# A change to a kernel

A Trainium2 kernel in raw Bass. Each change is traced through the code before it is run; then its result is given, and at the end why.

## The inputs

From the reference program:

~~~python
kernel_name = 'mk_gnn_preln_d2_gnn_r16_3212a0'
~~~

The reference program's inputs, by name, type and shape:

~~~text
x: float32 [6250, 16]
src: int32 [206250]
dst: int32 [206250]
edge_attr_16: float32 [206250, 16]
edge_type_230: int32 [206250]
L0_gnn_rel_weight: float32 [230, 16, 16]
L0_gnn_loop_weight: float32 [16, 16]
L0_gnn_rel_emb: float32 [230, 16]
L1_gnn_W_msg: float32 [16, 256]
L1_gnn_b_msg: float32 [256]
L1_gnn_W_attn: float32 [16, 256]
L1_gnn_b_attn: float32 [256]
~~~

## The kernel

This version passes the check below. Parts that the changes do not touch are left out, as marked.

~~~python
from contextlib import ExitStack
import concourse.bass as bass
from concourse import mybir
F32 = mybir.dt.float32
BF16 = mybir.dt.bfloat16
I32 = mybir.dt.int32
I16 = mybir.dt.int16
U32 = mybir.dt.uint32
ALU = mybir.AluOpType
ACT = mybir.ActivationFunctionType
AX = mybir.AxisListType
ds = bass.ds
N, D, E, R = 6250, 16, 206250, 230
PN = 125
C = N // PN
GP = 128
GC = -(-N // GP)
LASTP = N - (GC - 1) * GP
IO = D * D
BLK = 6
NBW = 8
S = BLK * NBW
MINB = 3
HALF = BLK // 2
NHW, MINH = 2 * NBW, 2 * MINB
NV = 128
# ... lines 27 to 29 left out
NW = 9 * WCH
KE = 6 * D + 4
HI, MID, LO = 0, 3 * D, 5 * D
# ... lines 33 to 35 left out
ROW = 110
NROW = E // ROW
# ... lines 38 to 43 stand in the diff
EPS = 1e-6
MIN_NORM = 1e-10
# ... lines 46 to 52 stand in the diff
            return ctx.enter_context(nc.sbuf_tensor(name, shape, dt))
        def sem(name):
            return ctx.enter_context(nc.semaphore(name))
        arena = sb("arena", [128, 2 * S * IO])
        def at(off, n, p=PN, dt=F32):
            v = arena[0:p, off:off + n]
            return v if dt is F32 else v.bitcast(dt)
# ... lines 60 to 70 left out
        src_sb = at(17300, EPP, dt=I32)
        htan6 = at(18960, C * KT // 2).bitcast(BF16).rearrange("p (c j k) -> p c j k", j=6, k=D + 1)
        winint, winpos = at(o, WCH, GC, I32), at(o + WCH, WCH, GC)
# ... lines 74 to 79 stand in the diff
            return at(o + NROW + (C + 1) * ROW + i * C * D, GC * D, GP).rearrange("p (c d) -> p c d", d=D)
# ... lines 81 to 87 stand in the diff
        tabtmp = stage[0:1, 4608:4608 + NW // 2].bitcast(I16)
        wraw, wres = stage[0:D + 1, 11100:11100 + 2 * IO], stage[0:D + 1, 11612:11612 + 2 * IO]
# ... lines 90 to 97 left out
        sl = work[0:GP, S * D:S * D + 6 * S].rearrange("p (j s) -> p j s", s=S)
        macc = work[0:GP, 0:BLK * IO].rearrange("p (s c) -> p s c", c=IO)
# ... lines 100 to 116 stand in the diff
        h2 = gtmp(4)
        lamsum = sb("lamsum", [GP, GC + 1])
        tabs = sb("tabs", [128, NW], I16)
        ident = sb("ident", [128, 128])
        identb = sb("identb", [128, 128], BF16)
        tri = sb("tri", [PN, PN])
        ones = sb("ones", [GP, GP])
# ... lines 124 to 130 stand in the diff
        iotaf = sb("iotaf", [GP, NV])
        firsts = sb("firsts", [PN, RPP])
        cnt = sb("cnt", [PN, C + 1])
        rowi = sb("rowi", [PN, C + 1], I32)
        start0 = sb("start0", [PN, C + 1])
        key = sb("key", [PN, C])
# ... lines 137 to 142 stand in the diff
        nrm = sb("nrm", [GP, 8, C])
        bstf = sb("bstf", [GP, 2])
        bst = sb("bst", [GP, 2], I32)
        rem = sb("rem", [GP, 2])
        keep = sb("keep", [GP, 2])
        keepbig = sb("keepbig", [GP, 2])
        blkidx = sb("blkidx", [GP, 2, S], I32)
# ... lines 150 to 161 stand in the diff
        psW = ctx.enter_context(nc.psum_tensor("psW", [128, 2, 1024], F32))
        psS = ctx.enter_context(nc.psum_tensor("psS", [128, 512], F32))
# ... lines 164 to 176 stand in the diff
        tgath, hgath = (m["tg0"], m["tg1"]), (m["hg0"], m["hg1"])
        block = ctx.enter_context(nc.Block())
        def bc(v, n):
            return v.unsqueeze(len(v.shape)).to_broadcast(list(v.shape) + [n])
# ... lines 181 to 183 left out
        def window(eng, k):
            v = eng.value_load(tabgn[:, ds(k, 1)], min_val=0, max_val=GC * NHW + NHW - 1)
            return v // NHW, v % NHW + 1
# ... lines 187 to 189 left out
        def _(sp):
            sp.dma_start(rec[:, :, 0:D], x.rearrange("(p c) d -> p c d", p=PN)).then_inc(m["x_in"], 16)
            sp.dma_start(dst_sb, dst.rearrange("(p e) -> p e", p=PN)).then_inc(m["dst_in"], 16)
            sp.wait_ge(m["wzero"], 1)
            sp.dma_start(relW[0:D, 0:RO].rearrange("i (r o) -> i r o", o=D), relw.rearrange("r i o -> i r o")).then_inc(m["relw_in"], 16)
            sp.dma_start(relW[D:D + 1, 0:RO], relemb.rearrange("(a r) o -> a (r o)", a=1)).then_inc(m["relw_in"], 16)
# ... lines 196 to 202 stand in the diff
            sp.wait_ge(m["rsplit"], 1)
            for j, part in enumerate((0, 1, 2, 0, 1, 0)):
                sp.dma_start(relW6[j * (D + 1):(j + 1) * (D + 1), :], rparts[:, part, :]).then_inc(m["relw6_in"], 16)
# ... lines 206 to 213 stand in the diff
                    sp.wait_ge(m["tbl_sb"], t * 8 + (4 * j + 4 + 2))
# ... lines 215 to 230 stand in the diff
            pool.memset(tri[:], 1.0).then_inc(m["init"], 1)
# ... lines 232 to 238 left out
            pool.wait_ge(m["firsts_ready"], 1)
            pool.dma_start(first_d.rearrange("(p c) -> p c", p=PN), firsts[:]).then_inc(m["firsts_dram"], 16)
# ... lines 241 to 243 left out
            for c in range(C + 1):
                pool.indirect_dma_start(out=dstblk[:, c, :], out_offset=None, in_=dst.rearrange("(r w) -> r w", w=ROW),
                                        in_offset=bass.IndirectOffsetOnAxis(ap=rowi[:, c:c + 1].bitcast(U32), axis=0)).then_inc(m["rows_in"], 16)
# ... lines 247 to 249 left out
            for c in range(C):
                pool.indirect_dma_start(out=info_d, out_offset=bass.IndirectOffsetOnAxis(ap=ranki[:, c:c + 1].bitcast(U32), axis=0),
                                        in_=rec[:, c, :], in_offset=None).then_inc(m["info_dram"], 16)
# ... lines 253 to 255 left out
            for a in (0, full // 2):
                pool.dma_start(info[:, a:a + full // 2, :],
                               info_d[a * GP:(a + full // 2) * GP, :].rearrange("(g p) w -> p g w", p=GP)).then_inc(m["info_in"], 16)
            pool.dma_start(info[0:LASTP, full, :], info_d[full * GP:N, :]).then_inc(m["info_in"], 16)
            pool.wait_ge(m["win_ready"], 16)
            pairs = pool.value_load(npair[0:1, 0:1], min_val=(GC + 1) // 2, max_val=NW // 2 - 2)
# ... lines 262 to 268 stand in the diff
            def pair_block(w, q):
                pool.wait_ge(m["bst_ready"], w + 1)
                pool.sem_inc(m["passed"], 1)
                pool.indirect_dma_start(out=blkidx[:, q, :], out_offset=None, in_=pairp_d.rearrange("(e a) -> e a", a=1),
                                        in_offset=bass.IndirectOffsetOnAxis(ap=bst[:, q:q + 1].bitcast(U32), axis=0)).then_inc(m["blk_in"], 16)
            def gather(rows, idx, q, b, n, done):
                for s in range(b * n, (b + 1) * n):
                    pool.indirect_dma_start(out=gath[:, q, s, :], out_offset=None, in_=rows,
                                            in_offset=bass.IndirectOffsetOnAxis(ap=idx[:, q, s:s + 1].bitcast(U32), axis=0)).then_inc(done[q], 16)
            pair_block(0, 0)
            with pool.Fori(0, pairs) as i:
                for q in range(2):
                    k = 2 * i + q
                    _, nh = window(pool, k)
                    pool.wait_ge(m["blk_in"], 16 * k + 16)
                    pool.wait_ge(m["l0_math"], k + 1)
                    pool.sem_inc(m["passed"], 1)
                    for b in range(MINH):
                        gather(table_d, blkidx, q, b, HALF, tgath)
                    if q:
                        pool.wait_ge(tgath[0], pool.snap(cum[0]) * (16 * HALF))
                        pool.sem_inc(m["passed"], 1)
                    else:
                        with pool.If(i > 0):
                            pool.wait_ge(tgath[1], pool.snap(cum[1]) * (16 * HALF))
                            pool.sem_inc(m["passed"], 1)
                    pair_block(k + 1, 1 - q)
                    for b in range(MINH, NHW):
                        with pool.If(nh > b):
                            gather(table_d, blkidx, q, b, HALF, tgath)
                    pool.reg_add(cum[q], cum[q], nh)
# ... lines 300 to 327 stand in the diff
                w = pool.snap(sent)
                pool.wait_ge(m["fin"], w + 1)
                pool.sem_inc(m["passed"], 1)
                with pool.If(w > 0):
                    pool.wait_ge(m["out_done"], w * 16)
                    pool.sem_inc(m["passed"], 1)
# ... lines 334 to 360 stand in the diff
        @block.tensor
        def _(pe):
# ... lines 363 to 389 left out
            nc.tensor.matmul(psS[0:PN, NV:2 * NV], tri[:], ncls, start=True, stop=True).then_inc(m["cls_ps"], 1)
# ... lines 391 to 397 left out
            pairs, nstep = steps(pe)
# ... lines 399 to 406 left out
            cumb, nhp = pe.alloc_register("cumBp"), pe.alloc_register("nhPrev")
# ... lines 408 to 414 stand in the diff
                    for j in range(8):
                        last = nc.tensor.transpose(psTb[0:KE, t % 3, j, 0:GP], efs[:, 8 * t + j, :], identb[0:GP, 0:GP])
                    last.then_inc(m["efT_ps"], 1)
# ... lines 418 to 423 left out
            def exp_sums(q, h):
                for s in range(h * HALF, (h + 1) * HALF):
                    nc.tensor.matmul(psS[0:GP, 0:IO], ident[0:GP, 0:GP], score[:, q, s, :], start=False, stop=False)
            def prod_sums(h):
# ... lines 428 to 434 stand in the diff
                for q in range(2):
                    k = 2 * i + q
                    _, nh = window(pe, k)
                    nb = blocks(nh)
                    tb, prev = pe.snap(cumb), pe.snap(nhp)
                    pe.wait_ge(m["efT_sb"], k * (S // 8) + (S // 8 + 3))
                    for h in range(NHW):
# ... lines 442 to 445 left out
                                weights(0, q, h, tb * 4)
# ... lines 447 to 457 stand in the diff
                            if h < MINH:
# ... lines 459 to 471 left out
            prev = pe.snap(nhp)
# ... lines 473 to 479 stand in the diff
            nc.scalar.activation(nrm[0:PN, 1, :], nrm[0:PN, 0, :], ACT.Sqrt).then_inc(m["std_ready"], 1)
# ... lines 481 to 483 left out
            nc.scalar.copy(rparts[:, 0, :], relW).then_inc(m["rhi_done"], 1)
            act.wait_ge(m["rres_done"], 1)
            nc.scalar.copy(rparts[:, 1, :], relW).then_inc(m["rmid_done"], 1)
# ... lines 487 to 494 left out
                        act.sem_inc(m["passed"], 1)
# ... lines 496 to 510 left out
            pairs = act.value_load(npair[0:1, 0:1], min_val=(GC + 1) // 2, max_val=NW // 2 - 2)
            with act.Fori(0, pairs) as i:
                for q in range(2):
# ... lines 514 to 517 left out
                    nc.scalar.activation(sl[:, 3, :], sl[:, 2, :], ACT.Tanh, scale=SQC).then_inc(m["th_ready"], 1)
# ... lines 519 to 522 left out
            act.wait_ge(m["hnorm"], 3)
# ... lines 524 to 552 stand in the diff
                        nc.scalar.activation(v, v, ACT.Exp).then_inc(m["exp_done"], 1)
                    with act.If(nh % 2 > 0):
                        act.wait_ge(m["sub_done"], tb + nb)
                        v = score[:, q, ds((nh - 1) // 2 * BLK, HALF), :]
                        nc.scalar.activation(v, v, ACT.Exp).then_inc(m["exp_done"], 1)
                    act.reg_add(cumb, cumb, nb)
        @block.vector
# ... lines 560 to 566 stand in the diff
            V.memset(urow[:, 0:IO], -BIG)
# ... lines 568 to 582 left out
            def tt(o, a, b, op):
                V.tensor_tensor(o, a, b, op)
                V.drain()
            def ts(o, a, s1, s2, op0, op1=None):
                if op1 is None:
                    V.tensor_scalar(o, a, s1, None, op0)
                else:
                    V.tensor_scalar(o, a, s1, s2, op0, op1)
                V.drain()
# ... lines 592 to 604 left out
            V.tensor_copy(firsts[:], dst_sb.rearrange("p (r w) -> p r w", w=ROW)[:, :, 0]).then_inc(m["firsts_ready"], 1)
# ... lines 606 to 630 left out
            V.tensor_tensor(relW, relW, rparts[:, 0, :], ALU.subtract)
# ... lines 632 to 637 stand in the diff
            V.tensor_copy(nodeid[:], nodei[:])
            V.tensor_copy(iotaf[:], iotai[:])
            V.drain()
            dve.wait_ge(m["firstrow_in"], 16)
# ... lines 642 to 645 left out
            ts(cnt[:], cnt[:], -1.0, 0.0, ALU.add, ALU.max)
# ... lines 647 to 652 stand in the diff
            V.drain()
# ... lines 654 to 725 left out
            V.tensor_copy(nidx[:, 0:GC - 1], info[:, 0:GC - 1, 2 * D + 2])
# ... lines 727 to 732 stand in the diff
            ts(col[:, 5:6], col[:, 5:6], -float(GC), None, ALU.add)
# ... lines 734 to 737 left out
            pairs, nstep = steps(dve)
# ... lines 739 to 759 left out
            deg = info[:, :, 2 * D + 1]
            def window_start(w, q, done):
                g, _ = window(dve, w)
                n = tabs[0:GP, ds(w, 1)]
                V.scalar_tensor_tensor(bstf[:, q:q + 1], n, float(S), start[:, ds(g, 1)], ALU.mult, ALU.add)
                V.scalar_tensor_tensor(rem[:, q:q + 1], n, -float(S), deg[:, ds(g, 1)], ALU.mult, ALU.add)
                V.tensor_scalar(keep[:, q:q + 1], n, 1.0, None, ALU.min)
                V.drain()
                V.tensor_scalar(keepbig[:, q:q + 1], keep[:, q:q + 1], -1.0, 2.0 * BIG, ALU.add, ALU.mult)
                V.tensor_scalar(bst[:, q:q + 1], bstf[:, q:q + 1], float(E), None, ALU.min)
                V.drain().then_inc(done, 1)
# ... lines 771 to 776 stand in the diff
                    k = 2 * i + q
                    G = gath[:, q, :, :]
                    g, nh = window(dve, k)
                    dve.reg_add(cum[q], cum[q], nh)
                    V.tensor_scalar(valid[:, q, :], iotaf[:, 0:S], rem[:, q:q + 1], None, ALU.is_lt)
                    if q:
                        dve.wait_ge(m["blk_in"], 16 * k)
                        dve.sem_inc(m["passed"], 1)
# ... lines 785 to 787 left out
                            dve.sem_inc(m["passed"], 1)
# ... lines 789 to 810 left out
                    V.tensor_tensor(numer[:, ds(g, 1), :].rearrange("p a d -> p (a d)"),
# ... lines 812 to 821 stand in the diff
            V.tensor_scalar(nrm[:, 0, 0:GC], deg[:, 0:GC], 1.0, None, ALU.max).then_inc(m["hnorm"], 1)
# ... lines 823 to 863 left out
            norm_relu(h2, xnew[:, 0:GC, :], gtmp(3), nrm[:, :, 0:GC], m["hnorm"], m["hnorm_out"], 3)
# ... lines 865 to 923 stand in the diff
                        hb = gath[:, q, ds(b * BLK + HALF * s, HALF), :]
                        V.tensor_tensor(dst_ap.rearrange("p s (i o) -> p s i o", o=D),
                                        psW[0:GP, s, 0:HALF * IO].rearrange("p (s i o) -> p s i o", i=D, o=D),
                                        bc(hb, D), ALU.mult).then_inc(m["w_free"], free)
# ... lines 928 to 930 left out
                        V.drain()
# ... lines 932 to 938 stand in the diff
                    with dve.If(odd > 0):
# ... lines 940 to 962 stand in the diff
                        for s in range(halves):
# ... lines 964 to 968 left out
                        V.tensor_tensor(pr, pr, blk.rearrange("p s c -> p (s c)"), ALU.mult).then_inc(m["q_ready"], 1)
# ... lines 970 to 972 left out
                        messages(last, 1)
# ... lines 974 to 981 stand in the diff
    import numpy as _np
# ... lines 983 to 991 left out
    scratch = [nc.dram_tensor(n, s, t, kind="Internal").ap() for n, s, t in (
# ... lines 993 to 997 left out
~~~

## The check

Each version is built for the chip and then run in the instruction-level simulator with its race detector on. The run must end, and the outputs must be finite and agree with the reference within bounds. A version can fail by a data race, a semaphore race, a deadlock, NaN or inf, wrong values, a read of memory that it has not written, or a refusal by the build. The simulator fills memory that was never written with NaN and refuses most reads of bytes that still belong to an earlier tile.

## Change 1, to the kernel above

~~~diff
--- before.py
+++ after.py
@@ -38,6 +38,9 @@
 RPP = NROW // PN
 EPP = E // PN
 INFO = 2 * D + 4
+ERP = E // PN
+ECH = 50
+CHR = ERP // ECH
 BIG = 2.0 ** 120
 CURV = 0.01
 SQC = 0.1
@@ -46,7 +49,8 @@
 BALL = 1e-5
 LN_EPS = 1e-5
 def build(nc, x, src, dst, efeat, etype, relw, loopw, relemb, wmsg, bmsg, wattn, battn, out, scratch):
-    table_d, srcp_d, pairp_d, efp_d, h2_d, first_d, info_d = scratch
+    table_d, srcp_d, pairp_d, _, h2_d, first_d, info_d = scratch
+    ef6_d = nc.dram_tensor("ef6", ((E + S) * KE,), BF16, kind="Internal").ap()
     ctx = ExitStack()
     with ctx:
         def sb(name, shape, dt=F32):
@@ -74,6 +78,9 @@
         winhot, winrel = at(o + 2 * WCH, WCH, GC), at(o + 3 * WCH, WCH, GC)
         lhs = at(21200, 3 * GP, GC).rearrange("p (j n) -> p j n", j=3)
         rec = at(22700, C * INFO).rearrange("p (c w) -> p c w", w=INFO)
+        efc = at(0, 2 * CHR * D).rearrange("p (q r d) -> p q r d", q=2, d=D)
+        efres = at(2 * CHR * D, CHR * D).rearrange("p (r d) -> p r d", d=D)
+        ef6 = at(3 * CHR * D, CHR * KE).bitcast(BF16).rearrange("p (q r k) -> p q r k", q=2, k=KE)
         def tmp(i):
             return at(o + NROW + (C + 1) * ROW + i * C * D, C * D).rearrange("p (c d) -> p c d", d=D)
         def gtmp(i):
@@ -81,7 +88,8 @@
         stage = sb("stage", [128, RING * BLK * IO + S * KE // 2 + S * GP])
         prod = stage[0:GP, 0:RING * BLK * IO]
         o2 = RING * BLK * IO
-        efs = stage[0:GP, o2:o2 + S * KE // 2].bitcast(BF16).rearrange("p (s k) -> p s k", k=KE)
+        efrow = stage[0:GP, o2:o2 + S * KE // 2].bitcast(BF16)
+        efs = efrow.rearrange("p (s k) -> p s k", k=KE)
         o2 += S * KE // 2
         efT = stage[0:KE, o2:o2 + S * GP].bitcast(BF16).rearrange("k (q s n) -> k q s n", q=2, n=GP)
         tabgn = stage[127:128, o2:o2 + NW // 2].bitcast(I16)
@@ -100,17 +108,14 @@
         def col256(j, n=1):
             return work[0:GP, BLK * IO + j * IO:BLK * IO + (j + n) * IO]
         mold, ratio = col256(0), col256(1)
-        mred = ratio
-        total = col256(2, 2).rearrange("p (a c) -> p a c", a=2)
-        mnew = col256(4, 2).rearrange("p (q c) -> p q c", q=2)
-        diff = col256(6, 2).rearrange("p (q c) -> p q c", q=2)
+        total = col256(2, 2)
+        mnew, diff = col256(4), col256(5)
         cfac = col256(8, 2).rearrange("p (q c) -> p q c", q=2)
         gath = sb("gath", [GP, 2, S, D])
         efraw = sb("efraw", [GP, 2, max(S * D, EPP // 2)])
         et_sb = efraw[0:PN, :, :].rearrange("p q n -> p (q n)")[:, 0:EPP].bitcast(I32)
         pair_sb = et_sb
-        efin = efraw[:, 0, 0:S * D].rearrange("p (s d) -> p s d", d=D)
-        efres = efraw[:, 1, 0:S * D].rearrange("p (s d) -> p s d", d=D)
+        carry = efraw[:, 0, 0:2 * IO]
         wst = sb("wst", [KE, 2 * IO], BF16)
         info = sb("info", [GP, GC + 1, INFO])
         xnew = sb("xnew", [GP, GC + 1, D])
@@ -124,7 +129,7 @@
         zero = sb("zero", [1, 512], BF16)
         urow = sb("urow", [1, 2 * IO], BF16)
         pad1 = sb("pad1", [1, D])
-        padrow = gath[0:1, 0, :, :].rearrange("p s d -> p (s d)")
+        padrow = gath[0:1, :, :, :].rearrange("p q s d -> p (q s d)")
         nodei = sb("nodei", [PN, C + 1], I32)
         nodeid = sb("nodeid", [PN, C + 1])
         iotai = sb("iotai", [GP, NV], I32)
@@ -137,6 +142,7 @@
         rank = sb("rank", [PN, C])
         ranki = sb("ranki", [PN, C], I32)
         nidx = sb("nidx", [GP, GC + 1], I32)
+        nidx1 = sb("nidx1", [GP, GC + 1], I32)
         col = sb("col", [GC, 8])
         npairf = sb("npairf", [GP, 1])
         npair = sb("npair", [GP, 1], I32)
@@ -150,12 +156,15 @@
         hidx = sb("hidx", [GP, 2, S], I32)
         valid = sb("valid", [GP, 2, S])
         wv = work[0:GP, 0:2 * WCH].rearrange("p (a n) -> p a n", a=2)
-        valid2 = sb("valid2", [GP, S])
+        winst = sb("winst", [GP, 2, 2])
+        winno = sb("winno", [GP, 2])
+        ebst = sb("ebst", [GP, 2], I32)
+        erem = sb("erem", [GP, 2])
+        ekeep = sb("ekeep", [GP, 2])
+        ekeepbig = sb("ekeepbig", [GP, 2])
         npad = sb("npad", [GP, 1])
         lsum = sb("lsum", [GP, 1])
         nsum = sb("nsum", [GP, D])
-        gx = sb("gx", [GP, 2, D + 1])
-        gid = sb("gid", [GP, 2], I32)
         orow = sb("orow", [GP, 2, D])
         oidx = sb("oidx", [GP, 2], I32)
         ft = sb("ft", [GP, D])
@@ -164,13 +173,13 @@
         psT = ctx.enter_context(nc.psum_tensor("psT", [128, 12, 128], F32))
         psTb = psT[:, :, :].rearrange("p a n -> p (a n)").bitcast(BF16).rearrange("p (t s n) -> p t s n", t=3, n=128)
         names = ("x_in dst_in edges_in relw_in wts_in wzero pads_ready const var_ready std_ready htan_ready hT_ps hT_sb "
-                 "tbl_ps tbl_sb tbl_out0 tbl_out1 firsts_ready firsts_dram firstrow_in rows_ready rows_in "
-                 "cls_ready cls_ps pair_ready pair_out srcp_out efp_out pad_out "
+                 "srcp_ready tbl_ps tbl_sb tbl_out0 tbl_out1 firsts_ready firsts_dram firstrow_in rows_ready rows_in "
+                 "cls_ready cls_ps pair_ready pair_out srcp_out pad_out efc_in0 efc_in1 ef6_split ef6_out0 ef6_out1 "
                  "loop_ready rhi_done rres_done rmid_done rsplit relw6_in rec_ready info_dram info_in deg_T plan_col plan_ps "
                  "win_ready win_hot win_ps "
                  "passed tab_ready wraw_in wsplit win_iota loop_n loop_t "
                  "bst_ready blk_in tg0 tg1 l0_math n2_ready th_ready hnorm hnorm_out h2_ready h2_out "
-                 "bst1_ready src_in ef_in idx_ready hi_done res_done mid_done lo_done valid_in "
+                 "keep_ready src_in ef_in valid_in mold_ready tot_done carry_done "
                  "hg0 hg1 h_free efT_ps efT_sb w_ready w_free d_ready c_ready "
                  "sub_done exp_done q_ready q_free sum_done sum_read fin out_done init").split()
         m = {n: sem("s_" + n) for n in names}
@@ -196,7 +205,6 @@
             sp.dma_start(relW[0:D, RO:RO + D], loopw).then_inc(m["relw_in"], 16)
             sp.dma_start(src_sb, src.rearrange("(p e) -> p e", p=PN)).then_inc(m["edges_in"], 16)
             sp.dma_start(et_sb, etype.rearrange("(p e) -> p e", p=PN)).then_inc(m["edges_in"], 16)
-            sp.dma_start(srcp_d[0:E].rearrange("(a b) -> a b", b=250), src.rearrange("(a b) -> a b", b=250)).then_inc(m["srcp_out"], 16)
             for j, (wt, bias) in enumerate(((wattn, battn), (wmsg, bmsg))):
                 sp.dma_start(wraw[0:D, j * IO:(j + 1) * IO], wt).then_inc(m["wraw_in"], 16)
                 sp.dma_start(wraw[D:D + 1, j * IO:(j + 1) * IO], bias.rearrange("(a c) -> a c", a=1)).then_inc(m["wraw_in"], 16)
@@ -206,8 +214,12 @@
             sp.wait_ge(m["pads_ready"], 1)
             sp.dma_start(srcp_d[E:E + S].rearrange("(a b) -> a b", a=1), padrow[:, 0:S].bitcast(I32)).then_inc(m["pad_out"], 16)
             sp.dma_start(pairp_d[E:E + S].rearrange("(a b) -> a b", a=1), padrow[:, 0:S].bitcast(I32)).then_inc(m["pad_out"], 16)
-            sp.dma_start(efp_d[E * D:(E + S) * D].rearrange("(a b) -> a b", a=1), padrow).then_inc(m["pad_out"], 16)
-            sp.dma_start(h2_d[N:N + 1, :], pad1[:]).then_inc(m["pad_out"], 16)
+            for a in range(2):
+                sp.dma_start(ef6_d[E * KE + a * (S * KE // 2):E * KE + (a + 1) * (S * KE // 2)].rearrange("(a b) -> a b", a=1),
+                             padrow[:, 0:S * KE // 4].bitcast(BF16)).then_inc(m["pad_out"], 16)
+            sp.dma_start(h2_d[0:1, :], pad1[:]).then_inc(m["pad_out"], 16)
+            sp.wait_ge(m["srcp_ready"], 1)
+            sp.dma_start(srcp_d[0:E].rearrange("(p e) -> p e", p=PN), src_sb).then_inc(m["srcp_out"], 16)
             rows = table_d.rearrange("(p c r) d -> p c (r d)", p=PN, c=C)
             with sp.Fori(0, C // 2) as t:
                 for j in range(2):
@@ -215,16 +227,34 @@
                     for a, b in ((0, 112), (112, PN)):
                         sp.dma_start(rows[a:b, ds(2 * t + j, 1), :].rearrange("p a n -> p (a n)"),
                                      tbl[a:b, j, :]).then_inc(m[f"tbl_out{j}"], 16)
-            sp.dma_start(efp_d[0:E * D].rearrange("(a b) -> a b", b=1375),
-                         efeat.rearrange("e d -> (e d)").rearrange("(a b) -> a b", b=1375)).then_inc(m["efp_out"], 16)
             sp.wait_ge(m["wsplit"], 1)
             for j, part in enumerate((0, 1, 2, 0, 1, 0)):
                 sp.dma_start(wst[j * D:(j + 1) * D, :], wparts[0:D, part, :]).then_inc(m["wts_in"], 16)
             for part in range(3):
                 sp.dma_start(wst[6 * D + part:6 * D + part + 1, :], wparts[D:D + 1, part, :]).then_inc(m["wts_in"], 16)
             sp.dma_start(wst[KE - 1:KE, :], urow[:]).then_inc(m["wts_in"], 16)
-            sp.wait_ge(m["efp_out"], 16)
             sp.wait_ge(m["wts_in"], 16 * 10)
+            sp.wait_ge(m["tbl_out0"], 2 * 16 * (C // 2))
+            sp.wait_ge(m["tbl_out1"], 2 * 16 * (C // 2))
+            efrows = efeat.rearrange("(p c r) d -> p c (r d)", p=PN, c=ECH)
+            ef6rows = ef6_d[0:E * KE].rearrange("(p c n) -> p c n", p=PN, c=ECH)
+            def chunk_in(c, j):
+                sp.dma_start(efc[:, j, :, :].rearrange("p r d -> p (r d)"), efrows[:, c, :]).then_inc(m[f"efc_in{j}"], 16)
+            for j in range(2):
+                chunk_in(j, j)
+            def chunk_out(rows, j):
+                sp.dma_start(rows, ef6[:, j, :, :].rearrange("p r k -> p (r k)")).then_inc(m[f"ef6_out{j}"], 16)
+            with sp.Fori(0, ECH // 2 - 1) as t:
+                for j in range(2):
+                    sp.wait_ge(m["ef6_split"], t * 2 + (j + 1))
+                    chunk_out(ef6rows[:, ds(2 * t + j, 1), :].rearrange("p a n -> p (a n)"), j)
+                    sp.dma_start(efc[:, j, :, :].rearrange("p r d -> p (r d)"),
+                                 efrows[:, ds(2 * t + (j + 2), 1), :].rearrange("p a n -> p (a n)")).then_inc(m[f"efc_in{j}"], 16)
+            for j in range(2):
+                sp.wait_ge(m["ef6_split"], ECH - 1 + j)
+                chunk_out(ef6rows[:, ECH - 2 + j, :], j)
+            for j in range(2):
+                sp.wait_ge(m[f"ef6_out{j}"], 16 * (ECH // 2))
         @block.gpsimd
         def _(pool):
             pool.memset(ident[:], 0.0).then_inc(m["init"], 1)
@@ -262,7 +292,7 @@
             pool.wait_ge(m["tbl_out0"], 2 * 16 * (C // 2))
             pool.wait_ge(m["tbl_out1"], 2 * 16 * (C // 2))
             pool.wait_ge(m["pair_out"], 16)
-            pool.wait_ge(m["pad_out"], 16 * 4)
+            pool.wait_ge(m["pad_out"], 16 * 5)
             cum = [pool.alloc_register("cumP0"), pool.alloc_register("cumP1")]
             for r in cum:
                 pool.reg_mov(r, 0)
@@ -300,28 +330,51 @@
             pool.wait_ge(m["blk_in"], pairs * 32 + 16)
             pool.sem_inc(m["passed"], 1)
             pool.wait_ge(m["srcp_out"], 16)
-            pool.wait_ge(m["efp_out"], 16)
-            def edge_block(w, q, first=False):
-                pool.wait_ge(m["bst1_ready"], w + 1)
-                if not first:
-                    pool.wait_ge(m["res_done"], w)
-                pool.sem_inc(m["passed"], 1)
-                off = bass.IndirectOffsetOnAxis(ap=bst[:, q:q + 1].bitcast(U32), axis=0)
+            pool.wait_ge(m["ef6_out0"], 16 * (ECH // 2))
+            pool.wait_ge(m["ef6_out1"], 16 * (ECH // 2))
+            G = nc.gpsimd
+            def edge_start(w, q):
+                g, _ = window(pool, w)
+                G.tensor_copy(winst[:, q, :].unsqueeze(1), info[:, ds(g, 1), 2 * D:2 * D + 2])
+                G.tensor_copy(winno[:, q:q + 1], tabs[0:GP, ds(w, 1)])
+                G.drain()
+                G.tensor_scalar(erem[:, q:q + 1], winno[:, q:q + 1], -float(S), winst[:, q, 1:2], ALU.mult, ALU.add)
+                G.tensor_scalar(winst[:, q, 0:1], winno[:, q:q + 1], float(S), winst[:, q, 0:1], ALU.mult, ALU.add)
+                G.tensor_scalar(ekeep[:, q:q + 1], winno[:, q:q + 1], 1.0, None, ALU.min)
+                G.drain()
+                G.tensor_scalar(ekeepbig[:, q:q + 1], ekeep[:, q:q + 1], -1.0, 2.0 * BIG, ALU.add, ALU.mult)
+                G.tensor_scalar(ebst[:, q:q + 1], winst[:, q, 0:1], float(E), None, ALU.min)
+                G.drain().then_inc(m["keep_ready"], 1)
+            def src_block(q):
                 pool.indirect_dma_start(out=blkidx[:, q, :], out_offset=None, in_=srcp_d.rearrange("(e a) -> e a", a=1),
-                                        in_offset=off).then_inc(m["src_in"], 16)
-                pool.indirect_dma_start(out=efraw[:, 0, 0:S * D], out_offset=None, in_=efp_d.rearrange("(e d) -> e d", d=D),
-                                        in_offset=off).then_inc(m["ef_in"], 16)
-            edge_block(0, 0, first=True)
+                                        in_offset=bass.IndirectOffsetOnAxis(ap=ebst[:, q:q + 1].bitcast(U32), axis=0)).then_inc(m["src_in"], 16)
+            def edge_rows(q):
+                pool.indirect_dma_start(out=efrow, out_offset=None, in_=ef6_d.rearrange("(e k) -> e k", k=KE),
+                                        in_offset=bass.IndirectOffsetOnAxis(ap=ebst[:, q:q + 1].bitcast(U32), axis=0)).then_inc(m["ef_in"], 16)
+            def edge_ids(w, q):
+                pool.wait_ge(m["src_in"], 16 * w + 16)
+                G.tensor_scalar(valid[:, q, :], iotaf[:, 0:S], erem[:, q:q + 1], None, ALU.is_lt)
+                G.drain()
+                G.tensor_tensor(hidx[:, q, :], blkidx[:, q, :], valid[:, q, :], ALU.mult)
+                G.drain()
+            def edge_valid(w, q):
+                pool.wait_ge(m["ef_in"], 16 * w + 16)
+                G.tensor_scalar(efs[:, :, KE - 1], iotaf[:, 0:S], erem[:, q:q + 1], None, ALU.is_ge)
+                G.drain().then_inc(m["valid_in"], 1)
+            def carry_over(w, q):
+                pool.wait_ge(m["tot_done"], w + 1)
+                pool.wait_ge(m["c_ready"], w + 1)
+                G.tensor_tensor(carry.rearrange("p (a c) -> p a c", a=2), total.rearrange("p (a c) -> p a c", a=2),
+                                cfac[:, q, :].unsqueeze(1).to_broadcast([GP, 2, IO]), ALU.mult).then_inc(m["carry_done"], 1)
+            edge_start(0, 0)
+            src_block(0)
+            edge_rows(0)
             pool.wait_ge(m["h2_ready"], 1)
             for c in range(GC):
-                pool.indirect_dma_start(out=h2_d, out_offset=bass.IndirectOffsetOnAxis(ap=nidx[:, c:c + 1].bitcast(U32), axis=0),
-                                        in_=h2[:, c, :], in_offset=None, bounds_check=N - 1, oob_is_err=False).then_inc(m["h2_out"], 16)
-            def residue(w):
-                pool.wait_ge(m["hi_done"], w + 1)
-                nc.gpsimd.tensor_tensor(efres, efin, efs[:, :, HI:HI + D], ALU.subtract).then_inc(m["res_done"], 1)
-            def last_part(w):
-                pool.wait_ge(m["mid_done"], w + 1)
-                nc.gpsimd.tensor_tensor(efs[:, :, LO:LO + D], efres, efs[:, :, MID:MID + D], ALU.subtract).then_inc(m["lo_done"], 1)
+                pool.indirect_dma_start(out=h2_d, out_offset=bass.IndirectOffsetOnAxis(ap=nidx1[:, c:c + 1].bitcast(U32), axis=0),
+                                        in_=h2[:, c, :], in_offset=None, bounds_check=N, oob_is_err=False).then_inc(m["h2_out"], 16)
+            edge_ids(0, 0)
+            edge_valid(0, 0)
             sent = pool.alloc_register("sent")
             pool.reg_mov(sent, 0)
             def scatter(q):
@@ -334,27 +387,50 @@
                 pool.indirect_dma_start(out=out, out_offset=bass.IndirectOffsetOnAxis(ap=oidx[:, q:q + 1].bitcast(U32), axis=0),
                                         in_=orow[:, q, :], in_offset=None, bounds_check=N - 1, oob_is_err=False).then_inc(m["out_done"], 16)
                 pool.reg_add(sent, sent, 1)
+            for r in cum:
+                pool.reg_mov(r, 0)
             pool.wait_ge(m["h2_out"], 16 * GC)
             with pool.Fori(0, pairs) as i:
                 for q in range(2):
                     k = 2 * i + q
                     _, nh = window(pool, k)
-                    pool.wait_ge(m["idx_ready"], k + 1)
                     pool.wait_ge(m["h_free"], k + 1)
                     pool.sem_inc(m["passed"], 1)
-                    residue(k)
-                    edge_block(k + 1, 1 - q)
                     for b in range(MINH):
                         gather(h2_d, hidx, q, b, HALF, hgath)
-                        if b == MINH // 2 - 1:
-                            last_part(k)
+                        if b == 1:
+                            pool.wait_ge(m["mold_ready"], k + 1)
+                            edge_start(k + 1, 1 - q)
+                            src_block(1 - q)
+                        if b == 2:
+                            if q:
+                                edge_valid(k, q)
+                            else:
+                                with pool.If(i > 0):
+                                    edge_valid(k, q)
                     for b in range(MINH, NHW):
                         with pool.If(nh > b):
                             gather(h2_d, hidx, q, b, HALF, hgath)
+                    if q:
+                        pool.wait_ge(hgath[0], pool.snap(cum[0]) * (16 * HALF))
+                        pool.sem_inc(m["passed"], 1)
+                    else:
+                        with pool.If(i > 0):
+                            pool.wait_ge(hgath[1], pool.snap(cum[1]) * (16 * HALF))
+                            pool.sem_inc(m["passed"], 1)
+                    pool.reg_add(cum[q], cum[q], nh)
+                    edge_ids(k + 1, 1 - q)
+                    pool.wait_ge(m["efT_ps"], k * (S // 8) + (S // 8))
+                    edge_rows(1 - q)
+                    if q:
+                        carry_over(k - 1, 0)
+                    else:
+                        with pool.If(i > 0):
+                            carry_over(k - 1, 1)
                     with pool.If(i > 0):
                         scatter(q)
-            residue(2 * pairs)
-            last_part(2 * pairs)
+            edge_valid(2 * pairs, 0)
+            carry_over(2 * pairs - 1, 1)
             for q in range(2):
                 scatter(q)
             pool.wait_ge(m["out_done"], pairs * 32)
@@ -408,7 +484,6 @@
             pe.reg_mov(cumb, 0)
             pe.reg_mov(nhp, 0)
             def transposes(w):
-                pe.wait_ge(m["lo_done"], w + 1)
                 pe.wait_ge(m["valid_in"], w + 1)
                 for t in range(S // 8):
                     pe.wait_ge(m["efT_sb"], w * (S // 8) + (t + 1))
@@ -428,7 +503,9 @@
                 for s in range(HALF):
                     c0 = (h % (2 * RING) * HALF + s) * IO
                     nc.tensor.matmul(psS[0:GP, IO:2 * IO], ident[0:GP, 0:GP], prod[:, c0:c0 + IO], start=False, stop=False)
-            def close_sums():
+            def close_sums(w):
+                pe.wait_ge(m["carry_done"], w + 1)
+                nc.tensor.matmul(psS[0:GP, :], ident[0:GP, 0:GP], carry, start=False, stop=False)
                 nc.tensor.matmul(psS[0:GP, :], zero[:, 0:GP], zero[:], start=False, stop=True).then_inc(m["sum_done"], 1)
             transposes(0)
             with pe.Fori(0, pairs) as i:
@@ -447,11 +524,12 @@
                         with pe.If(prev > h):
                             exp_sums(1 - q, h)
                     with pe.If(prev > 0):
-                        close_sums()
+                        close_sums(k - 1)
                     for h in range(2):
                         weights(IO, q, h, tb * 4 + nb * 2)
                     transposes(k + 1)
                     pe.wait_ge(m["sum_read"], k + 1)
+                    pe.wait_ge(m["tot_done"], k + 1)
                     nc.tensor.matmul(psS[0:GP, :], zero[:, 0:GP], zero[:], start=True, stop=False)
                     for b in range(NBW):
                         for h in range(2 * b + 2, min(2 * b + 4, NHW)):
@@ -473,7 +551,7 @@
             for h in range(NHW):
                 with pe.If(prev > h):
                     exp_sums(1, h)
-            close_sums()
+            close_sums(2 * pairs - 1)
         @block.scalar
         def _(act):
             act.wait_ge(m["var_ready"], 1)
@@ -524,29 +602,31 @@
             nc.scalar.activation(nrm[:, 1, 0:GC], nrm[:, 0, 0:GC], ACT.Sqrt).then_inc(m["hnorm_out"], 1)
             cumb = act.alloc_register("cumBa")
             act.reg_mov(cumb, 0)
-            def split(w):
-                act.wait_ge(m["ef_in"], 16 * w + 16)
-                nc.scalar.copy(efs[:, :, HI:MID].rearrange("p s (t d) -> p s t d", d=D),
-                               efin.unsqueeze(2).to_broadcast([GP, S, 3, D])).then_inc(m["hi_done"], 1)
-                act.wait_ge(m["res_done"], w + 1)
-                nc.scalar.copy(efs[:, :, MID:LO].rearrange("p s (t d) -> p s t d", d=D),
-                               efres.unsqueeze(2).to_broadcast([GP, S, 2, D])).then_inc(m["mid_done"], 1)
             def copies(w, q):
                 for t in range(S // 8):
                     act.wait_ge(m["efT_ps"], w * (S // 8) + (t + 1))
                     nc.scalar.copy(efT[:, q, 8 * t:8 * t + 8, 0:GP], psTb[0:KE, t % 3, :, 0:GP]).then_inc(m["efT_sb"], 1)
-            split(0)
+            act.wait_ge(m["d_ready"], 1)
             copies(0, 0)
             with act.Fori(0, pairs) as i:
                 for q in range(2):
                     k = 2 * i + q
-                    split(k + 1)
-                    copies(k + 1, 1 - q)
+                    act.wait_ge(m["keep_ready"], k + 1)
+                    nc.scalar.activation(mold, mnew, ACT.Identity, bias=ekeepbig[:, q:q + 1],
+                                         scale=ekeep[:, q:q + 1]).then_inc(m["mold_ready"], 1)
                     _, nh = window(act, k)
                     nb = blocks(nh)
                     tb = act.snap(cumb)
-                    act.wait_ge(m["d_ready"], k + 1)
-                    nc.scalar.activation(cfac[:, q, :], diff[:, q, :], ACT.Exp).then_inc(m["c_ready"], 1)
+                    act.wait_ge(m["d_ready"], k + 2)
+                    nc.scalar.activation(cfac[:, q, :], diff, ACT.Exp).then_inc(m["c_ready"], 1)
+                    if q:
+                        act.wait_ge(m["sum_done"], k)
+                        nc.scalar.copy(total, psS[0:GP, :]).then_inc(m["tot_done"], 1)
+                    else:
+                        with act.If(i > 0):
+                            act.wait_ge(m["sum_done"], k)
+                            nc.scalar.copy(total, psS[0:GP, :]).then_inc(m["tot_done"], 1)
+                    copies(k + 1, 1 - q)
                     with act.Fori(0, nh // 2) as b:
                         act.wait_ge(m["sub_done"], tb + b + 1)
                         v = score[:, q, ds(b * BLK, BLK), :]
@@ -560,7 +640,7 @@
         def _(dve):
             V = nc.vector
             for name, n in (("tbl_sb", 2), ("l0_math", 2), ("h_free", 2), ("efT_sb", 3), ("w_free", 2), ("q_free", RING),
-                            ("sum_read", 1)):
+                            ("sum_read", 1), ("tot_done", 1), ("mold_ready", 1)):
                 dve.sem_inc(m[name], n)
             V.memset(relW[:, RO:RO + D], 0.0)
             V.drain().then_inc(m["wzero"], 1)
@@ -632,6 +712,8 @@
             V.drain().then_inc(m["rres_done"], 1)
             dve.wait_ge(m["edges_in"], 32)
             V.scalar_tensor_tensor(pair_sb, src_sb, float(R), et_sb, ALU.mult, ALU.add).then_inc(m["pair_ready"], 1)
+            V.drain()
+            V.tensor_scalar(src_sb, src_sb, 1.0, None, ALU.add).then_inc(m["srcp_ready"], 1)
             dve.wait_ge(m["rmid_done"], 1)
             V.tensor_tensor(rparts[:, 2, :], relW, rparts[:, 1, :], ALU.subtract)
             V.drain().then_inc(m["rsplit"], 1)
@@ -647,6 +729,7 @@
             V.tensor_copy(rowi[:], cnt[:]).then_inc(m["rows_ready"], 1)
             dve.wait_ge(m["hT_ps"], (C + 7) // 8)
             dve.wait_ge(m["rows_in"], 16 * (C + 1))
+            dve.wait_ge(m["srcp_out"], 16)
             tt(less, dstblk, bc(nodeid[:], ROW), ALU.is_lt)
             row_sum(start0[:], less)
             V.scalar_tensor_tensor(start0[:], cnt[:], float(ROW), start0[:], ALU.mult, ALU.add)
@@ -727,6 +810,9 @@
             V.tensor_copy(nidx[:, GC - 1:GC + 1], npad[:, :].to_broadcast([GP, 2]))
             V.drain()
             V.tensor_copy(nidx[0:LASTP, GC - 1:GC], info[0:LASTP, GC - 1, 2 * D + 2:2 * D + 3])
+            V.drain()
+            V.tensor_scalar(nidx1[:], nidx[:], 1.0, None, ALU.add)
+            V.tensor_scalar(info[:, :, 2 * D + 3], info[:, :, 2 * D + 1], 1.0, None, ALU.min)
             ts(col[:, 5:6], nodeid[0:GC, 0:1], 1.0 / C, None, ALU.mult)
             ts(col[:, 5:6], col[:, 5:6], MAGIC, None, ALU.add)
             ts(col[:, 5:6], col[:, 5:6], -MAGIC, None, ALU.add)
@@ -771,6 +857,22 @@
             cum = [dve.alloc_register("cumV0"), dve.alloc_register("cumV1")]
             for r in cum:
                 dve.reg_mov(r, 0)
+            def split_chunk(t, j):
+                dve.wait_ge(m[f"efc_in{j}"], t * 16 + 16)
+                raw = efc[:, j, :, :]
+                V.tensor_copy(ef6[:, j, :, HI:MID].rearrange("p r (t d) -> p r t d", d=D),
+                              raw.unsqueeze(2).to_broadcast([PN, CHR, 3, D]))
+                V.drain()
+                tt(efres, raw, ef6[:, j, :, HI:HI + D], ALU.subtract)
+                V.tensor_copy(ef6[:, j, :, MID:LO].rearrange("p r (t d) -> p r t d", d=D),
+                              efres.unsqueeze(2).to_broadcast([PN, CHR, 2, D]))
+                V.drain()
+                V.tensor_tensor(ef6[:, j, :, LO:LO + D], efres, ef6[:, j, :, MID:MID + D], ALU.subtract)
+                V.drain().then_inc(m["ef6_split"], 1)
+            dve.wait_ge(m["tbl_out0"], 2 * 16 * (C // 2))
+            dve.wait_ge(m["tbl_out1"], 2 * 16 * (C // 2))
+            V.memset(ef6[:, :, :, 6 * D:6 * D + 3], 1.0)
+            V.memset(ef6[:, :, :, KE - 1:KE], 0.0)
             window_start(0, 0, m["bst_ready"])
             with dve.Fori(0, pairs) as i:
                 for q in range(2):
@@ -812,10 +914,13 @@
                                     numer[:, ds(g, 1), :].rearrange("p a d -> p (a d)"), nsum[:], ALU.add)
                     V.tensor_tensor(lamsum[:, ds(g, 1)], lamsum[:, ds(g, 1)], lsum[:], ALU.add)
                     V.drain()
+                    with dve.If(i < ECH // 2):
+                        with dve.If(i > 0):
+                            dve.wait_ge(m[f"ef6_out{q}"], i * 16)
+                            dve.sem_inc(m["passed"], 1)
+                        split_chunk(i, q)
             dve.wait_ge(m["blk_in"], pairs * 32 + 16)
             dve.sem_inc(m["passed"], 1)
-            window_start(0, 0, m["bst1_ready"])
-            window_start(1, 1, m["bst1_ready"])
             A, B, T = gtmp(0), gtmp(1), gtmp(2)
             X0, Y = info[:, 0:GC, 0:D], info[:, 0:GC, D:2 * D]
             n0, n1, n2, n3, n4, n5 = (nrm[:, j, 0:GC] for j in (2, 3, 4, 5, 6, 7))
@@ -865,59 +970,43 @@
             V.drain().then_inc(m["h2_ready"], 1)
             V.memset(mnew, 0.0)
             V.memset(total, 0.0)
-            V.drain()
+            V.drain().then_inc(m["d_ready"], 1)
             sent = dve.alloc_register("sentV")
             dve.reg_mov(sent, 0)
             cumb, cumh = dve.alloc_register("cumBv"), dve.alloc_register("cumHv")
-            dve.reg_mov(cumb, 0)
-            dve.reg_mov(cumh, 0)
-            for r in cum:
+            code, gprev = dve.alloc_register("codeV"), dve.alloc_register("gPrevV")
+            for r in cum + [cumb, cumh, gprev]:
                 dve.reg_mov(r, 0)
-            def edge_ids(w, q):
-                dve.wait_ge(m["src_in"], 16 * w + 16)
-                ts(valid[:, q, :], iotaf[:, 0:S], rem[:, q:q + 1], None, ALU.is_lt)
-                V.scalar_tensor_tensor(valid2[:], blkidx[:, q, :], -float(N), valid[:, q, :], ALU.add, ALU.mult)
-                V.drain()
-                V.tensor_scalar(hidx[:, q, :], valid2[:], float(N), None, ALU.add)
-                V.drain().then_inc(m["idx_ready"], 1)
-            def edge_valid(w, q):
-                V.tensor_copy(efs[:, :, 6 * D:6 * D + 3], bc(valid[:, q, :], 3))
-                V.tensor_scalar(efs[:, :, KE - 1], valid[:, q, :], -1.0, 1.0, ALU.mult, ALU.add)
-                V.drain().then_inc(m["valid_in"], 1)
-            def finish(q, n):
-                dve.wait_ge(m["c_ready"], n)
-                tt(total, total, cfac[:, q, :].unsqueeze(1).to_broadcast([GP, 2, IO]), ALU.mult)
+            def next_code(k):
+                dve.reg_mov(code, dve.value_load(tabgn[:, ds(k, 1)], min_val=0, max_val=GC * NHW + NHW - 1))
+            def finish(q, n, k):
                 dve.wait_ge(m["sum_done"], n)
-                V.tensor_tensor(total, total, psS[0:GP, :].rearrange("p (a c) -> p a c", a=2), ALU.add)
+                V.reciprocal(ratio, psS[0:GP, 0:IO])
+                if k is not None:
+                    next_code(k)
+                V.drain()
+                V.tensor_tensor(ratio, ratio, psS[0:GP, IO:2 * IO], ALU.mult)
                 V.drain().then_inc(m["sum_read"], 1)
-                V.reciprocal(ratio, total[:, 0, :])
-                V.drain()
-                tt(ratio, ratio, total[:, 1, :], ALU.mult)
                 row_sum(ft[:], ratio.rearrange("p (i o) -> p o i", o=D))
-                V.scalar_tensor_tensor(orow[:, q, :], ft[:], gx[:, q, D:D + 1], gx[:, q, 0:D], ALU.mult, ALU.add)
-                V.tensor_copy(oidx[:, q:q + 1], gid[:, q:q + 1])
+                g = dve.snap(gprev, min_val=0, max_val=GC)
+                V.scalar_tensor_tensor(orow[:, q, :], ft[:], info[:, ds(g, 1), 2 * D + 3],
+                                       xnew[:, ds(g, 1), :].rearrange("p a d -> p (a d)"), ALU.mult, ALU.add)
+                V.tensor_copy(oidx[:, q:q + 1], nidx[:, ds(g, 1)])
                 V.drain().then_inc(m["fin"], 1)
             def row_free():
                 dve.reg_add(sent, sent, 16)
                 dve.wait_ge(m["out_done"], dve.snap(sent))
                 dve.sem_inc(m["passed"], 1)
-            edge_ids(0, 0)
-            edge_valid(0, 0)
+            next_code(0)
             with dve.Fori(0, pairs) as i:
                 for q in range(2):
                     k = 2 * i + q
-                    edge_ids(k + 1, 1 - q)
-                    g, nh = window(dve, k)
+                    v = dve.snap(code, min_val=0, max_val=GC * NHW + NHW - 1)
+                    g, nh = v // NHW, v % NHW + 1
                     nb = blocks(nh)
                     last, odd = (nh - 1) // 2, nh % 2
                     tb, th = dve.snap(cumb), dve.snap(cumh)
                     dve.reg_add(cum[q], cum[q], nh)
-                    V.tensor_scalar(mold, mnew[:, 1 - q, :], keep[:, q:q + 1], keepbig[:, q:q + 1], ALU.mult, ALU.add)
-                    V.tensor_copy(gx[:, q, 0:D], xnew[:, ds(g, 1), :].rearrange("p a d -> p (a d)"))
-                    V.tensor_scalar(gx[:, q, D:D + 1], deg[:, ds(g, 1)], 1.0, None, ALU.min)
-                    V.tensor_copy(gid[:, q:q + 1], nidx[:, ds(g, 1)])
-                    V.drain()
-                    window_start(k + 2, q, m["bst1_ready"])
                     dve.wait_ge(hgath[q], dve.snap(cum[q]) * (16 * HALF))
                     def times_h(dst_ap, b, s, at0, free=1):
                         dve.wait_ge(m["w_ready"], at0 + (s + 1))
@@ -932,7 +1021,6 @@
                     scores(0)
                     scores(1)
                     V.tensor_tensor(macc, score[:, q, 0:BLK, :], score[:, q, BLK:2 * BLK, :], ALU.max)
-                    edge_valid(k + 1, 1 - q)
                     with dve.Fori(2, nh // 2) as b:
                         scores(b)
                         V.tensor_tensor(macc, macc, score[:, q, ds(b * BLK, BLK), :], ALU.max)
@@ -940,23 +1028,28 @@
                         scores(last, 1)
                         V.tensor_tensor(macc[:, 0:HALF, :], macc[:, 0:HALF, :], score[:, q, ds(last * BLK, HALF), :], ALU.max)
                     V.drain()
-                    V.tensor_reduce(mred, macc.rearrange("p s c -> p c s"), AX.X, ALU.max)
+                    tt(macc[:, 0:HALF, :], macc[:, 0:HALF, :], macc[:, HALF:BLK, :], ALU.max)
+                    dve.wait_ge(m["mold_ready"], k + 2)
+                    V.tensor_tensor(macc[:, 0, :], macc[:, 0, :], macc[:, 1, :], ALU.max)
+                    V.tensor_tensor(macc[:, 2, :], macc[:, 2, :], mold, ALU.max)
                     V.drain()
-                    tt(mnew[:, q, :], mred, mold, ALU.max)
-                    V.tensor_tensor(diff[:, q, :], mold, mnew[:, q, :], ALU.subtract).then_inc(m["d_ready"], 1)
+                    tt(mnew, macc[:, 0, :], macc[:, 2, :], ALU.max)
+                    V.tensor_tensor(diff, mold, mnew, ALU.subtract).then_inc(m["d_ready"], 1)
                     if q:
                         with dve.If(i > 0):
                             row_free()
-                        finish(0, k)
+                        finish(0, k, k + 1)
                     else:
                         with dve.If(i > 1):
                             row_free()
                         with dve.If(i > 0):
-                            finish(1, k)
+                            finish(1, k, k + 1)
+                        with dve.Else():
+                            next_code(1)
                     def messages(b, halves=2):
                         n = halves * HALF
                         blk = score[:, q, ds(b * BLK, n), :]
-                        V.tensor_tensor(blk, blk, mnew[:, q, :].unsqueeze(1).to_broadcast([GP, n, IO]),
+                        V.tensor_tensor(blk, blk, mnew.unsqueeze(1).to_broadcast([GP, n, IO]),
                                         ALU.subtract).then_inc(m["sub_done"], 1)
                         dve.wait_ge(m["q_free"], tb + b + 1)
                         par = (b % RING) * (BLK * IO)
@@ -974,8 +1067,9 @@
                     V.drain().then_inc(m["h_free"], 1)
                     dve.reg_add(cumb, cumb, nb)
                     dve.reg_add(cumh, cumh, nh)
+                    dve.reg_mov(gprev, g)
             row_free()
-            finish(1, pairs * 2)
+            finish(1, pairs * 2, None)
 _INS = ["x", "src", "dst", "edge_attr_16", "edge_type_230", "L0_gnn_rel_weight", "L0_gnn_loop_weight", "L0_gnn_rel_emb",
         "L1_gnn_W_msg", "L1_gnn_b_msg", "L1_gnn_W_attn", "L1_gnn_b_attn"]
 def kernel(**inputs):
~~~

### Trace

1. Hunks in order.
 - Constants ERP, ECH=50, CHR=33; `ef6_d` of (E+S)*KE bf16; arena views `efc`, `efres`, `ef6`; `efrow`.
 - `mnew`, `diff`, `total` are reshaped in `work`; `carry` lies in `efraw`; `padrow` covers both halves of gath; `nidx1`, `winst`, `winno`, `ebst`, `erem`, `ekeep`, `ekeepbig` are new.
 - Semaphores: srcp_ready, efc_in, ef6_split, ef6_out, keep_ready, mold_ready, tot_done, carry_done.
 - SP: shifted source ids, pads, chunk loop. Pool: window starts, ids, valid column, carry. PE: carry matmul. ACT: mold, total. DVE: id shift, chunk splits, shorter finish.

2. Shapes. E/125 = 1650 = 50*33. `efc` ends at 2*33*16 = 1056, `efres` at 1584, and `ef6` takes 33*100 words up to 4884, which is 6600 bf16 = 2*33*100. The pad row needs S*KE/4 = 1200 words and padrow has 1536. Pad DMAs are 1+1+2+1 = 5, matching `16 * 5`. The memset of padrow is left out.

3. Does the chunk pipeline overwrite live data? Both SP and DVE wait for `tbl_out0/1` at 2*16*(C//2) before touching arena 0..4884. At t=0, j=0 SP waits ef6_split 1, sends chunk 0, and reloads efc[0] with chunk 2; the split's final drain carries the increment, so efc was read. DVE at i=1 waits ef6_out0 16 before rewriting ef6[0]. In the middle, i=12, it waits 192 and efc_in 208. At i=24 chunks 48 and 49 are split; SP waits 49 and 50. `pairs` is at least (49+1)//2 = 25, so all 50 splits run. Pool waits both ef6_out at 400 before the edge phase, so score cannot overwrite unsent bytes. The pipeline holds.

4. Source shift. DVE reads src_sb for pair_sb, drains, adds 1, then increments srcp_ready. SP sends after that wait, and DVE waits `srcp_out` before the later scratch work. Stored ids are 1..N. `hidx` = blkidx*valid gives 0 for an invalid edge, and h2_d row 0 is pad1. Node rows go to nidx+1 with bounds_check=N, so N is included. The initial npad value is not printed. `nidx1` is computed after a drain.

5. Is an invalid edge still suppressed? The ones columns are now 1 in every real edge row, so there its attention weight row is bias plus edge terms minus 2**120; in fp32 the small part vanishes. The message half stays finite. Window exps are therefore 0 beside any real edge. A zero-degree row is multiplied by info column 2D+3 = min(deg,1). Whether another left-out line uses that column is not shown.

6. Pool operands. `erem`, `winst` and the valid column are SBUF; carry reads total and cfac, both SBUF. GpSimd touches no PSUM. Each owner partition works on its own data, so the Q7 cross-core hazard of the Trainium skill's GPSIMD page does not arise. Drains separate the dependent steps.

7. Edge buffers. Prologue: edge_rows gives ef_in 16, edge_valid(0) gives valid_in 1. At k=0 src_block(1), edge_ids(1), then efT_ps >= 6 and edge_rows(1). At k=1 edge_valid waits ef_in 32 and gives valid_in 2; PE `transposes(1)` in its window 0 needs 2. Can pool window 1 start? It needs h_free 2, seeded 2, and mold_ready 2, which ACT gives at window 0 before `copies(1)`. At k=10 pool needs h_free 11, DVE window 8 done, while PE window 9 waits for it. No cycle. The last trip asks valid_in 2P+1, given by `edge_valid(2 * pairs, 0)`. hidx[1-q] is rewritten only after the wait on hgath[1-q] for all gathers of k-1.

8. Mold chain. ACT at k waits keep_ready k+1, writes mold, and gives mold_ready k+2. Its previous wait d_ready k+1 follows DVE's last read of the old mold. DVE waits mold_ready k+2 before mnew and diff change, so ACT has read mnew and, by ScalarE FIFO, the old diff. Pool's wait k+1 protects ekeep[1-q]. For k=0: d_ready 1 covers the memsets of mnew and total.

9. Carry chain. carry_over(0): tot_done 1 (seeded), c_ready 1, total 0. PE window 1 waits carry_done 1, adds 512 fp32 columns, one bank, and gives sum_done 1. ACT window 1 copies total, tot_done 2; carry_over(1) at pool window 2 waits 2. carry is rewritten only after sum_done of its reader. Last: after the loop carry_over(2P-1) waits tot_done 2P from ACT's last window, then close_sums and finish follow. cfac[q] at k is rewritten after d_ready k+2, which follows DVE's wait on sum_done k-1, hence carry_done k-1. No stale read or deadlock.

10. Who frees psS? PE waits `sum_read` k+1 and `tot_done` k+1 before `start=True`; at k=1 both need 2. The bank is not cleared early. Do the two readers meet? ACT `nc.scalar.copy(total, psS[0:GP, :])` and DVE `V.reciprocal(ratio, psS[0:GP, 0:IO])` both wait only sum_done k. Nothing orders them. The Trainium skill's PSUM page says even ScalarE-read with VectorE-read in one bank and quadrant collides on silicon. Bytes are not changed by either, so it is not a data hazard on values; whether the simulator's detector reports two reads is not shown.

11. DVE finish. gprev holds the previous window's g, set by `dve.reg_mov(gprev, g)` at the end of each window; finish runs before that. next_code(1) is taken at k=0 through Else, and k+1 by finish afterwards; the final finish passes None. One PSUM input each in reciprocal and multiply. The max tree folds slots 0..2 with 3..5, then 0 with 1 and 2 with mold, disjoint writes, then both. Correct.

12. Weighing. The handshakes, counts and layouts close. The riskiest new access is the simultaneous ACT and DVE read of psS in step 10; against PE's rewrite it is closed by `pe.wait_ge(m["sum_read"], k + 1)` and `pe.wait_ge(m["tot_done"], k + 1)` together, and between the two readers it stays open as a bank conflict only. A pass is forecast, with that conflict as the main alternative.

Verdict before the run: it passes the check (chance of passing: 62 in 100).

### Result

The version was refused by the build.

~~~text
AssertionError: tensor_tensor on nc.gpsimd: an integer mult needs in0, in1 and out of one dtype, got dt.int32, dt.float32 and dt.int32 (neuron-cc: NCC_EBIR028 "Integer TensorTensor operation mult requires matching dtypes for all operands"); convert first, or use nc.vector.tensor_tensor
  line 1089, in kernel: build(nc, *args, out, scratch)
  line 258, in build: @block.gpsimd
  line 376, in _: edge_ids(0, 0)
  line 358, in edge_ids: G.tensor_tensor(hidx[:, q, :], blkidx[:, q, :], valid[:, q, :], ALU.mult)
~~~

## Trying a fix

The build refuses the multiply in `edge_ids(0, 0)`: on nc.gpsimd an integer `mult` needs one dtype for in0, in1 and out. The int32 of in0 is `blkidx`, the float32 of in1 is `valid`, and the int32 of out is `hidx`. The change moved id masking from DVE, whose `scalar_tensor_tensor` took the mixed operands, to this Pool instruction. Step 4 checked its values and not its dtypes. A repair can convert the ids before the product and the product back afterwards. Ids are at most 6250, so fp32 is exact. The bytes of `hidx[:, q, :]` can hold the float ids, because its old gathers are already waited for, and `valid` can take the product. Keeping all three operands float32 keeps the shared `valid` declaration. The other printed Pool `tensor_tensor`, in `carry_over`, is all float32.

~~~diff
--- before.py
+++ after.py
@@ -354,7 +354,10 @@
             def edge_ids(w, q):
                 pool.wait_ge(m["src_in"], 16 * w + 16)
+                G.tensor_copy(hidx[:, q, :].bitcast(F32), blkidx[:, q, :])
                 G.tensor_scalar(valid[:, q, :], iotaf[:, 0:S], erem[:, q:q + 1], None, ALU.is_lt)
                 G.drain()
-                G.tensor_tensor(hidx[:, q, :], blkidx[:, q, :], valid[:, q, :], ALU.mult)
+                G.tensor_tensor(valid[:, q, :], hidx[:, q, :].bitcast(F32), valid[:, q, :], ALU.mult)
+                G.drain()
+                G.tensor_copy(hidx[:, q, :], valid[:, q, :])
                 G.drain()
             def edge_valid(w, q):
~~~

The product now has three float32 operands, with copies converting on both sides and drains between dependent steps. No count, semaphore or allocation changes, and `valid` is not read again after `edge_ids` in the edge phase. The reused `hidx` half is free at both calls. The build stopped before the PE, ACT and DVE blocks, so a second refusal or a race in the large change may have been hidden; the two readers of psS remain the clearest doubt. Chance of passing: 62 in 100.

The patched version failed with a data race.

~~~text
PsumBankConflict: PSUM bank conflict (core 0): Activation READ(psS) and the earlier DVE READ(psS) both use PSUM bank 4, partitions 0-31, and nothing orders them: the earlier instruction is DVE instruction #1715 and engine Activation is only synchronized with DVE instructions through #1714. Two engines may not access one 2048-byte PSUM bank within the same 32-partition quadrant at the same time, reads included and whether or not their bytes overlap (here partitions 0-127 on DVE and 0-127 on Activation): the bank is one single-ported RAM per partition and the hardware does not arbitrate. On trn2 the NEFF runs to completion and NRT reports TRAINIUM_NC_ERROR_TYPE_PSUM_COLLISION (NRT_EXEC_COMPLETED_WITH_ERR, code 1004), a colliding read can return corrupted data and a colliding Activation or DVE write is mostly dropped; measured for every pairing of a PE write, an Activation read or write and a DVE read or write in one block, clean across quadrants and across banks. Order the two with a semaphore wait, or put them on different banks. (neuron-cc's scheduler fences such pairs, in a pass con
~~~

### A second try, on top of the first

The dtype refusal is gone, so the first cause and patch held; it hid the conflict that step 10 left open. The message, cut at its end, says that Activation READ(psS) is ordered against DVE only through #1714, while DVE instruction #1715 reads bank 4. In window k `nc.scalar.copy(total, psS[0:GP, :])` and the psS reads of `finish` both wait only for `sum_done` k. The new ACT copy set this off. The repair tried here orders the pair. `sum_read` is seeded with 1, and `finish` in window k raises it to k + 1 after a drain, so ACT can wait for k + 1 before its copy. Making DVE wait for `tot_done` would not suit the last `finish`, which has no ACT copy beside it. One later window is already ordered: PE waits for `tot_done` before it refills psS.

~~~diff
--- before.py
+++ after.py
@@ -623,4 +623,5 @@
                     act.wait_ge(m["d_ready"], k + 2)
                     nc.scalar.activation(cfac[:, q, :], diff, ACT.Exp).then_inc(m["c_ready"], 1)
+                    act.wait_ge(m["sum_read"], k + 1)
                     if q:
                         act.wait_ge(m["sum_done"], k)
~~~

At k=0 the seed satisfies the wait; at k=1 it needs `finish(0, k, k + 1)`. That finish depends on `sum_done` 1, hence `carry_over(0, 0)`, whose `tot_done` 1 and `c_ready` 1 come earlier. Later, `row_free` in window k needs Pool window k-1, which needs ACT only through window k-2. No cycle appears. All `sum_read` increments come from DVE in order. A further race or a value error in the large change remains possible. Chance of passing: 76 in 100.

The patched version passed the check.

The run confirms the two patches together; they were not run on a chip. The float product and the `sum_read` wait cure both faults. What is given up is the overlap of ACT's copy of psS with DVE's reads in `finish`; ACT's later `copies` and exponentials queue behind that wait too. No other printed Pool multiply mixes dtypes. No run tested the second edit without the first.

## Why change 1 failed

The refusal states its own rule for an integer mult on GpSimd. Before the change the masking ran on the Vector engine in `V.scalar_tensor_tensor(valid2[:], blkidx[:, q, :], -float(N), valid[:, q, :], ...)`, and the passing kernel built with those mixed dtypes.

The second fault rests on the PSUM page of the Trainium skill: two engines may not access one bank within one 32-partition quadrant at once, reads included. Before the change only DVE read the sums in psS, adding them into `total` and raising `sum_read` after a drain, and PE waited for that before its next `start=True`. The change gave psS a second reader on ACT. It made PE wait for both readers through `tot_done` and `sum_read`, but placed no wait between the readers.

On a chip. The build refuses this version, so no program exists and nothing reaches a chip.

The trace in hindsight. Step 6 went wrong. It set out to check the GpSimd operands but looked only at memory placement and partitions, listing `erem`, `winst` and the valid column, and never set down the dtypes of the multiply in `edge_ids`. Step 4 likewise took `hidx` = blkidx*valid as an operation that runs, although the printed declarations give it an int32 and a float32 input.

Step 10 found the two unordered readers of `psS`, correctly by the PSUM page, and then set them aside because no bytes change. Its conclusion that this is no data hazard on values is false: on trn2 a colliding read can return wrong data although neither engine writes. Step 12 kept them as a mere alternative. The run after the first try reported exactly that pair, so the conflict alone would have failed the version. An open bank conflict called for a forecast of failure, and the chance of 62 also ignored an unchecked class of fault.

Step 5 left open whether another line uses info column 2D+3; nothing in the runs turned on it.

To carry over. When an elementwise op with an integer operand moves from the Vector engine to GpSimd, write down the declared dtype of in0, in1 and out; an integer mult by `tensor_tensor` there is refused unless all three match. When a change gives a PSUM bank a second reader on another engine, in the same 32-partition quadrant, look for waits that order the two readers, directly or through other engines, and count a missing order as a fault even though neither writes.
